# A change to a kernel

A Trainium2 kernel in raw Bass. Each change is traced through the code before it is run; then its result is given, and at the end why.

## The inputs

From the reference program:

~~~python
kernel_name = 'mk_conv_preact_d1_conv_nchw64_r2_bae7de'
_drawn_inputs = setup_inputs
def setup_inputs(seed: int=0):
    np.random.seed(seed)
    _w = jnp.asarray
    def _rec_inputs():
        import jax
        import jax.numpy as jnp
        _gk = jax.random.key(seed)
        x = -9.26e-05 + 0.9999 * jax.random.normal(jax.random.fold_in(_gk, 1), (16, 32, 96, 96), jnp.float32)
        return x
    x = _rec_inputs()
    def _L0_conv_setup():
        import jax, jax.numpy as jnp
        import numpy as np
        NUM_FEAT = 32
        N_EXPERTS = 7
        RES_SCALE = 1.0
        def _conv2d_same(x_nchw, w_oihw, b):
            y = jax.lax.conv_general_dilated(x_nchw, w_oihw, window_strides=(1, 1), padding='SAME', dimension_numbers=('NCHW', 'OIHW', 'NCHW'))
            return y + b[None, :, None, None]
        key = jax.random.key(seed)
        ks = jax.random.split(key, 12)
        B, C, H, W = (16, NUM_FEAT, 96, 96)
        s = 0.05
        inp = {'x': jax.random.normal(ks[0], (B, C, H, W), jnp.float32), 'conv1_w': jax.random.normal(ks[1], (C, C, 3, 3), jnp.float32) * s, 'conv1_b': jax.random.normal(ks[2], (C,), jnp.float32) * s, 'conv2_w': jax.random.normal(ks[3], (C, C, 3, 3), jnp.float32) * s, 'conv2_b': jax.random.normal(ks[4], (C,), jnp.float32) * s, 'experts_w1': jax.random.normal(ks[5], (N_EXPERTS, C, C, 3, 3), jnp.float32) * s, 'experts_b1': jax.random.normal(ks[6], (N_EXPERTS, C), jnp.float32) * s, 'experts_w2': jax.random.normal(ks[7], (N_EXPERTS, C, C, 3, 3), jnp.float32) * s, 'experts_b2': jax.random.normal(ks[8], (N_EXPERTS, C), jnp.float32) * s, 'gate_w': jax.random.normal(ks[9], (N_EXPERTS, C), jnp.float32) * (1.0 / np.sqrt(C)), 'gate_b': jax.random.normal(ks[10], (N_EXPERTS,), jnp.float32) * 0.01}
        return inp
    _L0_conv_all = _L0_conv_setup()
    _L0_conv_in = {k: v for k, v in _L0_conv_all.items() if k in ('conv1_w', 'conv1_b', 'conv2_w', 'conv2_b', 'experts_w1', 'experts_b1', 'experts_w2', 'experts_b2', 'gate_w', 'gate_b')}
    del _L0_conv_all
    return {'x': x, 'L0_conv_conv1_w': _L0_conv_in['conv1_w'], 'L0_conv_conv1_b': _L0_conv_in['conv1_b'], 'L0_conv_conv2_w': _L0_conv_in['conv2_w'], 'L0_conv_conv2_b': _L0_conv_in['conv2_b'], 'L0_conv_experts_w1': _L0_conv_in['experts_w1'], 'L0_conv_experts_b1': _L0_conv_in['experts_b1'], 'L0_conv_experts_w2': _L0_conv_in['experts_w2'], 'L0_conv_experts_b2': _L0_conv_in['experts_b2'], 'L0_conv_gate_w': _L0_conv_in['gate_w'], 'L0_conv_gate_b': _L0_conv_in['gate_b']}
def setup_inputs(seed=0):
    import zlib
    import numpy as np
    out = dict(_drawn_inputs(seed))
    spreads = {}
    factors = {'L0_conv_conv1_b': 3.598,
     'L0_conv_experts_b1': 8.0,
     'L0_conv_experts_b2': 5.905,
     'L0_conv_gate_w': 64.0,
     'L0_conv_gate_b': 36.976}
    for name, (base, spread) in spreads.items():
        noise = np.random.default_rng([zlib.crc32(name.encode()), seed]).standard_normal(out[name].shape)
        drawn = base * np.exp(spread * noise) if base else spread * noise
        out[name] = jnp.asarray(drawn.astype(out[name].dtype))
    for name, factor in factors.items():
        out[name] = (out[name] * factor).astype(out[name].dtype)
    return out
~~~

## The kernel

This version passes the check below. Parts that the changes do not touch are left out, as marked.

~~~python
from contextlib import ExitStack
import concourse.bass as bass
from concourse import mybir
F32 = mybir.dt.float32
F16 = mybir.dt.float16
ALU = mybir.AluOpType
ACT = mybir.ActivationFunctionType
AX_X = mybir.AxisListType.X
P = 128
EPS = 1e-5
WS = 16.0
HS = 0.25
STRAIGHT, CROSSED = 0, 1
HI, LO = 0, 1
PRODUCTS = ((HI, HI), (HI, LO), (LO, HI))
WSETS = 3
# ... lines 17 to 23 stand in the diff
        self.i, self.c = i, c
    def plus(self, n):
        return Sample(self.i, self.c + n)
    @property
    def number(self):
        return self.i * RING + self.c
    @property
    def parity(self):
        return self.c % 2
    @property
    def ring(self):
        return self.c % RING
    @property
    def lap(self):
        return self.i + self.c // RING
    def known(self, value):
        return isinstance(self.i, int) and self.number == value
    def at_least(self, value):
        if not isinstance(self.i, int):
            assert self.c >= value or self.c + (LAPS - 1) * RING < value
        return self.c >= value
def build(nc, x, w1, b1, w2, b2, ew1, eb1, ew2, eb2, gw, gb, out):
    N, C, H, W = x.shape
    E = ew1.shape[0]
    G = P // C
    NB = H // G
    NS = NB + 1
    RP = W + 2
    GRP = 5
    SPG = NS // GRP
    PIX = NB * W
    TAPS = 3 * 2 * C
    E1 = E + 1
    assert G == 4 and NS == GRP * SPG and SPG * W <= 512 and E1 == 8
    STAT = 6
    SC = PIX // STAT
    LOAD = 16 * G
    STORE = 2 * LOAD
    ctx = ExitStack()
    with ctx:
        def sb(name, shape, dt=F32):
            return ctx.enter_context(nc.sbuf_tensor(name, shape, dt))
        def sem(name):
            return ctx.enter_context(nc.semaphore(name))
        img = [sb(f"img{i}", [P, NB, W]) for i in range(RING)]
        xh = [sb(f"xh{i}", [P, NB, W]) for i in range(2)]
        a1 = [sb(f"a1_{i}", [P, 2, NB, RP], F16) for i in range(2)]
        c1 = [sb(f"c1_{i}", [P, 2, NS, RP], F16) for i in range(2)]
# ... lines 72 to 76 left out
        bank = sb("bank", [P, E1, 2, TAPS + 1])
        mix = sb("mix", [P, 2, 2, TAPS + 1])
        wts = [[sb(f"wts{i}_{k}", [P, 2, 2, TAPS], F16) for k in range(2)] for i in range(WSETS)]
# ... lines 80 to 82 left out
        ident = sb("ident", [P, P])
        pick = sb("pick", [P, C])
        same = sb("same", [P, P])
# ... lines 86 to 90 left out
        stats = [sb(f"stats{i}", [P, STAT, 6]) for i in range(RING)]
        mv = [sb(f"mv{i}", [P, 2]) for i in range(RING)]
        col = [sb(f"col{i}", [P, 16]) for i in range(RING)]
# ... lines 94 to 96 left out
        gate = [sb(f"gate{i}", [P, E]) for i in range(RING)]
        NUMBER, VEPS, NMEAN, RSTD, NBIAS, RS1, RB, B1, POOLED, NMAX, ESUM, RSUM, MEAN, VAR, SCALED, B2 = range(16)
        pg = [ctx.enter_context(nc.psum_tensor(f"pg{i}", [P, 512], F32)) for i in range(GRP)]
        pstat = ctx.enter_context(nc.psum_tensor("pstat", [P, 512], F32))
        pgate = ctx.enter_context(nc.psum_tensor("pgate", [P, 512], F32))
# ... lines 102 to 108 stand in the diff
        w_in = [sem(f"w_in{v}") for v in range(2)]
        s_in = sem("s_in")
        ident_ok = sem("ident_ok")
        table_ok = sem("table_ok")
        pads_ok = sem("pads_ok")
# ... lines 114 to 117 left out
        wt_ps = sem("wt_ps")
        wt_act = sem("wt_act")
        wt_dve = sem("wt_dve")
# ... lines 121 to 123 left out
        coef_ok = sem("coef_ok")
        xh_ok = sem("xh_ok")
        hi1_ok = sem("hi1_ok")
        lo1_ok = sem("lo1_ok")
        gwp_ok = sem("gwp_ok")
        gate_ps = sem("gate_ps")
        logit_ok = sem("logit_ok")
        expo_ok = sem("expo_ok")
        bias_ok = sem("bias_ok")
        mix_step = sem("mix_step")
        mix_ok = sem("mix_ok")
        whi_ok = sem("whi_ok")
        w_ok = sem("w_ok")
        res_ok = sem("res_ok")
        conv1_ps = sem("conv1_ps")
        hid_ok = sem("hid_ok")
        lo2_ok = sem("lo2_ok")
        conv2_ps = sem("conv2_ps")
        fin_ok = sem("fin_ok")
        dve_link = sem("dve_link")
# ... lines 144 to 150 left out
                self.eng.wait_ge(self.sem, self.base + self.n)
        def halves(t):
            return t[0:P // 2], t[P // 2:P]
        def g_parity(s, g):
# ... lines 155 to 160 stand in the diff
                assert t.c >= first and t.c + (LAPS - 1) * RING < N
                step(t, *args)
            elif first <= t.number < N:
                step(t, *args)
        def schedule(slot, eng, begin, first, last, link=None, per_slot=0):
# ... lines 166 to 168 left out
            with eng.Fori(0, LAPS) as i:
                if link:
                    link.base, link.n = i * (per_slot * RING) + start, 0
                for c in range(RING):
                    slot(Sample(i, first + c))
                if link:
                    assert link.n == per_slot * RING, link.n
            if link:
# ... lines 177 to 182 stand in the diff
            xv = x.rearrange("n c (k g) w -> n g c k w", g=G)
            ov = out.rearrange("n c (k g) w -> n g c k w", g=G)
            def load(t):
                if early(t):
                    for arrived, b0 in ((x_half[t.ring], 0), (x_in[t.ring], NB // 2)):
                        for g in range(G):
                            sp.dma_start(img[t.ring][g * C:(g + 1) * C, b0:b0 + NB // 2, :],
                                         xv[t.number, g, :, b0:b0 + NB // 2, :]).then_inc(arrived, 16)
                    return
                if not isinstance(t.i, int) or t.at_least(RING):
                    sp.wait_ge(stored[t.ring], STORE * (t.lap + 1))
                for g in range(G):
                    sp.dma_start(img[t.ring][g * C:(g + 1) * C, :, :],
                                 xv[t.number, g]).then_inc(x_in[t.ring], 16)
            def store(t, half):
# ... lines 198 to 201 left out
                for g0, g1 in pieces:
                    b0, b1 = g0 * SPG, min(g1 * SPG, NB)
                    sp.wait_ge(fin_ok, t.number * GRP + g1)
                    for g in range(G):
# ... lines 206 to 228 stand in the diff
        @block.tensor
        def _(pe):
            pe.wait_ge(ident_ok, 1)
            def transpose_table():
                pe.wait_ge(small_ok, 1)
                nc.tensor.transpose(pset[:, 0:32], small[:, :, :].rearrange("p g c -> p (g c)"),
                                    ident[0:32, 0:32]).then_inc(table_ps, 1)
            def transpose_kernels(n):
# ... lines 237 to 255 stand in the diff
            def gather_rows(t):
                pe.wait_ge(mv_ok, t.number + 1)
                nc.tensor.matmul(pstat[:, 0:3 * G], same[:, :],
                                 triples[t.parity][:, :, :].rearrange("p g a -> p (g a)"),
                                 start=True, stop=True).then_inc(rows_ps, 1)
            def logits(t):
                pe.wait_ge(gwp_ok, t.number + 1)
                if not t.known(0):
                    pe.wait_ge(logit_ok, t.number)
                nc.tensor.matmul(pgate[:, 0:E], ones[:, :], gwp[t.ring][:, :],
# ... lines 266 to 273 stand in the diff
                                pg[g][side * 64:side * 64 + 64, at:at + nb * W].rearrange("p (b w) -> p b w", w=W),
                                wts[s.c % WSETS][kind][:, v, weight, kw * 64:(kw + 1) * 64],
                                tile[:, image, b0:b0 + nb, kw:kw + W],
# ... lines 277 to 279 left out
            def conv1_sides(s, g):
                lo = g * SPG
                skip = 1 if g == 0 else 0
                return ((STRAIGHT, a1[s.parity], lo - 1 + skip, SPG - skip, skip * W),
# ... lines 284 to 314 stand in the diff
                    pe.wait_ge(hid_ok, (s.number + 1) * GRP + g + 1)
                n = min(SPG, NB - g * SPG)
# ... lines 317 to 336 stand in the diff
                run(conv1_group, s, 0, 2, 1)
# ... lines 338 to 344 stand in the diff
                run(conv2_group, s, -1, 0, 2)
                run(conv2_group, s, -1, 0, 3)
                run(conv2_group, s, -1, 0, 4)
            schedule(slot, pe, 1, 2, 16)
        @block.scalar
        def _(act):
            def load_kernels():
                for v, ew, bw in ((0, ew1, w1), (1, ew2, w2)):
                    kernels = ew.rearrange("e o c h w -> (e o) (c h w)")
                    act.dma_start(natural[:, v, 0, :], kernels[0:P, :]).then_inc(w_in[v], 16)
                    act.dma_start(natural[0:(E - 4) * C, v, 1, :], kernels[P:E * C, :]).then_inc(w_in[v], 16)
                    act.dma_start(natural[(E - 4) * C:P, v, 1, :],
                                  bw.rearrange("o c h w -> o (c h w)")).then_inc(w_in[v], 16)
            def copy_kernels(n):
                v, eg, part = n // 4, n // 2 % 2, n % 2
# ... lines 360 to 393 stand in the diff
                               mix[:, E % 2, :, 0:TAPS]).then_inc(whi_ok, 1)
            def hidden(s, g):
                c = col[s.ring]
                act.wait_ge(conv1_ps, s.number * GRP + g + 1)
                if not (s.known(0) and g < 2):
                    act.wait_ge(lo2_ok, s.number * GRP + g - 1)
                if g == 0 and s.at_least(2):
                    act.wait_ge(conv2_ps, (s.number - 1) * GRP)
                elif g == 0:
                    act.wait_ge(pads_ok, 2)
                j0, j1 = g * SPG, (g + 1) * SPG
                for o in (hid[g_parity(s, g)][:, :, :], a2[s.parity][:, HI, j0:j1, 1:1 + W]):
                    last = nc.scalar.activation(
                        o, pg[g][:, 0:SPG * W].rearrange("p (b w) -> p b w", w=W), ACT.Relu,
                        bias=c[:, B1:B1 + 1], scale=HS / WS)
                last.then_inc(hid_ok, 1)
            def cross2(t, half):
                if half == 1:
                    act.wait_ge(rim_ok, 2 * t.number + 1)
                else:
                    act.wait_ge(lo2_ok, (t.number + 1) * GRP)
                    if t.at_least(2):
                        act.wait_ge(conv2_ps, (t.number - 1) * GRP)
                d, a = (halves(k[t.parity])[half].rearrange("p a b w -> p a (b w)").bitcast(F32) for k in (c2, a2))
                first = (1 - half) * RP // 2
                last = nc.scalar.copy(d, a[:, :, first:first + NB * RP // 2])
# ... lines 420 to 438 stand in the diff
                run(hidden, s, 0, 0, 2)
                run(hidden, s, 0, 0, 3)
                run(normalise, s, 2, 2)
                run(hidden, s, 0, 0, 4)
                run(weights_high, s, 1, 2)
                run(high_part, s, 2, 2)
# ... lines 445 to 467 stand in the diff
                nc.vector.tensor_scalar(triples[t.parity][:, :, 2], row[:, 1, :], mv[t.ring][:, 1:2], None,
                                        ALU.mult).then_inc(mv_ok, 1)
            def channel_moments(t):
                c = col[t.ring]
                dve.wait_ge(rows_ps, t.number + 1)
                nc.vector.tensor_copy(c[:, NUMBER:NUMBER + 1], pstat[:, 0:1])
                link(nc.vector.bn_aggr(c[:, MEAN:VAR + 1], pstat[:, 0:3 * G]))
                nc.vector.tensor_scalar(c[:, NMEAN:NMEAN + 1], c[:, MEAN:MEAN + 1], -1.0, None, ALU.mult)
                nc.vector.tensor_scalar(c[:, VEPS:VEPS + 1], c[:, VAR:VAR + 1], EPS, None,
                                        ALU.add).then_inc(veps_ok, 1)
            def softmax_in(t):
                c = col[t.ring]
                dve.wait_ge(gate_ps, t.number + 1)
                link(nc.vector.scalar_tensor_tensor(out=logit[t.ring][:, :], in0=pgate[:, 0:E],
                                                    scalar=1.0 / G, in1=gbias[:, :],
                                                    op0=ALU.mult, op1=ALU.add))
                nc.vector.tensor_reduce(c[:, NMAX:NMAX + 1], logit[t.ring][:, :], AX_X, ALU.max,
                                        negate=True).then_inc(logit_ok, 1)
            def softmax_out(t):
                c = col[t.ring]
                dve.wait_ge(expo_ok, t.number + 1)
                link(nc.vector.reciprocal(c[:, RSUM:RSUM + 1], c[:, ESUM:ESUM + 1]))
# ... lines 490 to 512 stand in the diff
                for a, b in ((0, 1), (1, 0)):
                    last = nc.vector.tensor_copy(halves(cr)[a].rearrange("p v a b -> p (v a b)"),
                                                 halves(st)[b].rearrange("p v a b -> p (v a b)"))
                last.then_inc(w_ok, 1)
            def hidden_low(s, g):
                dve.wait_ge(hid_ok, s.number * GRP + g + 1)
                j0, j1 = g * SPG, (g + 1) * SPG
                nc.vector.tensor_tensor(a2[s.parity][:, LO, j0:j1, 1:1 + W], hid[g_parity(s, g)][:, :, :],
                                        a2[s.parity][:, HI, j0:j1, 1:1 + W], ALU.subtract).then_inc(lo2_ok, 1)
            def clear_rim(s, g):
                dve.wait_ge(lo2_ok, s.number * GRP + g + 1)
                p0, j = (P - 2 * C, 0) if g == 0 else (P - C, NS - 1)
                nc.vector.memset(a2[s.parity][p0:p0 + C, :, j, 1:1 + W], 0.0).then_inc(rim_ok, 1)
            def finish(s, g):
                dve.wait_ge(conv2_ps, s.number * GRP + g + 1)
                if g == 0:
                    dve.wait_ge(res_ok, s.number + 1)
                b0, b1 = g * SPG, min((g + 1) * SPG, NB)
                r = img[s.ring][:, b0:b1, :]
                nc.vector.scalar_tensor_tensor(
                    out=r, in0=pg[g][:, 0:(b1 - b0) * W].rearrange("p (b w) -> p b w", w=W),
                    scalar=1.0 / (WS * HS), in1=r, op0=ALU.mult, op1=ALU.add).then_inc(fin_ok, 1)
            def repeat_table():
                dve.wait_ge(s_in, 16 * 6)
                link(nc.vector.tensor_copy(small[:, 1, :], small[:, 0, :]))
                nc.vector.tensor_copy(small[:, 2:4, :], small[:, 0:2, :]).then_inc(small_ok, 1)
            def pad_kernels(v):
                dve.wait_ge(w_in[v], 16 * 3)
                for eg in range(2):
                    last = nc.vector.tensor_copy(padded[:, v, eg, :, 1:4, :],
                                             natural[:, v, eg, :].rearrange("p (c h w) -> p w h c", c=C, h=3))
                last.then_inc(padded_ok[v], 1)
            def row_constants():
# ... lines 546 to 551 left out
                for i in range(2):
                    last = nc.vector.tensor_copy(triples[i][:, :, 0], row[:, 1, :])
                link(last)
            def copy_table():
                dve.wait_ge(table_ps, 1)
                link(nc.vector.tensor_copy(table[:, :], pset[:, 0:3 * E + 2]))
                nc.vector.tensor_scalar(bank[:, :, :, TAPS:].rearrange("p e v a -> p v (e a)"),
                                        table[:, E:].rearrange("p (v e) -> p v e", v=2), WS, None,
                                        ALU.mult).then_inc(table_ok, 1)
            def copy_kernels(n):
                v, eg, part = n // 4, n // 2 % 2, n % 2
# ... lines 563 to 614 stand in the diff
                run(hidden_low, s, 0, 0, 0)
                run(aggregate, s, 2, 2)
                run(clear_rim, s, 0, 0, 0)
# ... lines 618 to 640 left out
        def _(pool):
# ... lines 642 to 653 left out
            nc.gpsimd.dma_start(gbias[:, :], gb.rearrange("(a e) -> a e", a=1).to_broadcast([P, E])).then_inc(s_in, 16)
            for straight, shifted in ((a1, c1), (a2, a2)):
                for i in range(2):
                    link(nc.gpsimd.memset(straight[i][:, :, :, 0:RP:RP - 1], 0.0))
                    last = nc.gpsimd.memset(shifted[i][:, :, 0:NS:NS - 1, :], 0.0)
                last.then_inc(pads_ok, 1)
            def coefficients(t):
# ... lines 661 to 663 left out
                nc.gpsimd.tensor_tensor(c[:, NBIAS:NBIAS + 1], c[:, NMEAN:NMEAN + 1], c[:, RSTD:RSTD + 1],
                                        ALU.mult).then_inc(coef_ok, 1)
# ... lines 666 to 668 left out
                link(nc.gpsimd.tensor_tensor(c[:, POOLED:POOLED + 1], c[:, SCALED:SCALED + 1],
                                             c[:, NBIAS:NBIAS + 1], ALU.add))
                if t.known(0):
# ... lines 672 to 687 stand in the diff
                link(nc.gpsimd.tensor_tensor(c[:, RB:RB + 1], c[:, B2:B2 + 1], c[:, NBIAS:NBIAS + 1], ALU.add))
            def residual(t):
                c = col[t.ring]
                for b0, b1 in ((0, NB // 2), (NB // 2, NB)):
                    last = nc.gpsimd.tensor_scalar(img[t.ring][:, b0:b1, :], img[t.ring][:, b0:b1, :],
# ... lines 693 to 707 stand in the diff
    import numpy as _np
    import concourse.bacc as _bacc
    from concourse import mybir as _mybir
# ... lines 711 to 722 left out
~~~

## The check

Each version is built for the chip and then run in the instruction-level simulator with its race detector on. The run must end, and the outputs must be finite and agree with the reference within bounds. A version can fail by a data race, a semaphore race, a deadlock, NaN or inf, wrong values, a read of memory that it has not written, or a refusal by the build. The simulator fills memory that was never written with NaN and refuses most reads of bytes that still belong to an earlier tile.

## Change 1, to the kernel above

~~~diff
--- before.py
+++ after.py
@@ -17,7 +17,7 @@
 RING = 6
 LAPS = 2
 EARLY = 2
-WARM = 7
+WARM = 8
 PARTS = 4
 class Sample:
     def __init__(self, i, c):
@@ -102,7 +102,11 @@
         pset = ctx.enter_context(nc.psum_tensor("pset", [P, 512], F32))
         x_in = [sem(f"x_in{i}") for i in range(RING)]
         crossed1 = [sem(f"crossed1_{i}") for i in range(RING)]
-        crossed1_high = [sem(f"crossed1_high{i}") for i in range(EARLY)]
+        crossed1_high = [[sem(f"crossed1_high{i}_{h}") for h in range(2)] for i in range(EARLY)]
+        crossed1_low = [sem(f"crossed1_low{i}") for i in range(EARLY)]
+        hi_half = sem("hi_half")
+        xh_half = sem("xh_half")
+        lo_half = sem("lo_half")
         crossed2 = sem("crossed2")
         stored = [sem(f"stored{i}") for i in range(RING)]
         x_half = [sem(f"x_half{i}") for i in range(EARLY)]
@@ -155,6 +159,10 @@
             return (s.c * GRP + g) % 2
         def early(t):
             return isinstance(t.i, int) and t.number < EARLY
+        def weight_sets(t, v=1):
+            return 2 * t.number + v + 1 if early(t) else t.number + EARLY + 1
+        def half_rows(h):
+            return h * NB // 2, (h + 1) * NB // 2
         def run(step, s, offset, first, *args):
             t = s.plus(offset)
             if not isinstance(t.i, int):
@@ -177,6 +185,8 @@
                 link.base, link.n = start + per_slot * RING * LAPS, 0
             for s in range(first + RING * LAPS, last + 1):
                 slot(Sample(0, s))
+        def kernels_ps(n):
+            return pg[n] if n < 4 else (pg[4], pset)[n % 2]
         block = ctx.enter_context(nc.Block())
         @block.sync
         def _(sp):
@@ -206,23 +216,41 @@
                         sp.dma_start(ov[t.number, g, :, b0:b1, :],
                                      img[t.ring][g * C:(g + 1) * C, b0:b1, :]).then_inc(stored[t.ring], 16)
             def cross1(t):
-                if early(t):
-                    parts = ((hi1_ok, HI, LO, crossed1_high[t.ring]), (lo1_ok, LO, 2, crossed1[t.ring]))
+                sp.wait_ge(lo1_ok, t.number + 1)
+                for half, d0 in ((0, 0), (1, 1)):
+                    sp.dma_start(halves(c1[t.parity])[half][:, :, d0:d0 + NB, :].rearrange("p a b w -> p a (b w)"),
+                                 halves(a1[t.parity])[half].rearrange("p a b w -> p a (b w)")
+                                 ).then_inc(crossed1[t.ring], 16)
+            def cross1_early(t, part, h):
+                b0, b1 = half_rows(h)
+                if part == HI:
+                    sp.wait_ge((hi_half, hi1_ok)[h], t.number + 1)
+                    done = crossed1_high[t.ring][h]
                 else:
-                    parts = ((lo1_ok, HI, 2, crossed1[t.ring]),)
-                for ready, p0, p1, done in parts:
-                    sp.wait_ge(ready, t.number + 1)
-                    for half, d0 in ((0, 0), (1, 1)):
-                        sp.dma_start(halves(c1[t.parity])[half][:, p0:p1, d0:d0 + NB, :].rearrange("p a b w -> p a (b w)"),
-                                     halves(a1[t.parity])[half][:, p0:p1].rearrange("p a b w -> p a (b w)")
-                                     ).then_inc(done, 16)
+                    sp.wait_ge((lo_half, lo1_ok)[h], t.number + 1)
+                    done = (crossed1_low[t.ring], crossed1[t.ring])[h]
+                for half in range(2):
+                    sp.dma_start(halves(c1[t.parity])[half][:, part, half + b0:half + b1, :].rearrange("p b w -> p (b w)"),
+                                 halves(a1[t.parity])[half][:, part, b0:b1, :].rearrange("p b w -> p (b w)")
+                                 ).then_inc(done, 16)
             load(Sample(0, 0))
+            load(Sample(0, 1))
+            cross1_early(Sample(0, 0), HI, 0)
+            cross1_early(Sample(0, 0), HI, 1)
+            load(Sample(0, 2))
+            cross1_early(Sample(0, 0), LO, 0)
+            cross1_early(Sample(0, 0), LO, 1)
+            cross1_early(Sample(0, 1), HI, 0)
+            cross1_early(Sample(0, 1), HI, 1)
+            load(Sample(0, 3))
+            cross1_early(Sample(0, 1), LO, 0)
+            cross1_early(Sample(0, 1), LO, 1)
             def slot(s):
-                run(load, s, 2, 1)
-                run(cross1, s, 0, 0)
+                run(load, s, 2, 4)
+                run(cross1, s, 0, 2)
                 run(store, s, -2, 0, 0)
                 run(store, s, -2, 0, 1)
-            schedule(slot, sp, -2, 2, 17)
+            schedule(slot, sp, 2, 2, 17)
             for b in range(RING):
                 images = len(range(b, N, RING)) + (2 if b == (N - 1) % RING else 1)
                 sp.wait_ge(stored[b], STORE * images)
@@ -237,19 +265,23 @@
                 v, eg, part = n // 4, n // 2 % 2, n % 2
                 if n % 4 == 0:
                     pe.wait_ge(padded_ok[v], 1)
-                if n >= 4:
-                    pe.wait_ge(wt_act if n % 2 == 0 else wt_dve, (n - 4) // 2 + 1)
+                if n == 5:
+                    pe.wait_ge(table_ok, 1)
+                elif n == 6:
+                    pe.wait_ge(wt_act, 3)
+                elif n == 7:
+                    pe.wait_ge(wt_dve, 3)
                 for j in range(3):
                     kw, row = divmod(part * 3 + j, 2)
                     last = nc.tensor.transpose(
-                        pg[n % 4][:, j * P:(j + 1) * P],
+                        kernels_ps(n)[:, j * P:(j + 1) * P],
                         padded[:, v, eg, kw, 1 - row:5 - row, :].rearrange("p h c -> p (h c)"),
                         ident[:, :])
                 last.then_inc(wt_ps, 1)
             def warm_up():
-                pe.wait_ge(whi_ok, 1)
+                pe.wait_ge(wt_dve, 2)
                 for _ in range(WARM):
-                    nc.tensor.matmul(pset[:, P:2 * P], ident[:, :], same[:, :], start=True, stop=True)
+                    nc.tensor.matmul(pg[3][:, 0:P], ident[:, :], same[:, :], start=True, stop=True)
             def wait_low_part(s):
                 pe.wait_ge(lo1_ok, s.number + 1)
                 pe.wait_ge(crossed1[s.ring], 32 * (s.lap + 1))
@@ -266,8 +298,6 @@
                                  start=True, stop=True).then_inc(gate_ps, 1)
             def products(v, s, g, pairs, *sides):
                 for image, weight in pairs:
-                    if early(s) and v == 0 and g == 0 and image == LO:
-                        wait_low_part(s)
                     for kw in range(3):
                         for side, (kind, tile, b0, nb, at) in enumerate(sides):
                             last = nc.tensor.matmul(
@@ -284,31 +314,36 @@
                         (CROSSED, c1[s.parity], lo, SPG, 0))
             def conv1_group(s, g):
                 if g == 0:
-                    pe.wait_ge(w_ok, s.number + 1)
-                    if early(s):
-                        pe.wait_ge(crossed1_high[s.ring], 32)
+                    pe.wait_ge(w_ok, weight_sets(s))
+                    wait_low_part(s)
+                pe.wait_ge(fin_ok, (s.number - 2) * GRP + g + 1)
+                products(0, s, g, PRODUCTS, *conv1_sides(s, g)).then_inc(conv1_ps, 1)
+            def early_conv1(s, g, part):
+                if part == HI:
+                    if g == 0:
+                        pe.wait_ge(w_ok, weight_sets(s, 0))
+                        pe.wait_ge(crossed1_high[s.ring][0], 32)
+                    elif g == 2:
+                        pe.wait_ge(crossed1_high[s.ring][1], 32)
+                    if s.known(0):
+                        pe.wait_ge(wt_act, 4 if g == GRP - 1 else 2)
                     else:
+                        pe.wait_ge(hid_ok, g + 1)
+                    products(0, s, g, PRODUCTS[:2], *conv1_sides(s, g))
+                else:
+                    if g == 0:
+                        pe.wait_ge(lo_half, s.number + 1)
+                        pe.wait_ge(crossed1_low[s.ring], 32)
+                    elif g == 2:
                         wait_low_part(s)
-                if s.at_least(2):
-                    pe.wait_ge(fin_ok, (s.number - 2) * GRP + g + 1)
-                else:
-                    pe.wait_ge(hid_ok, g + 1)
-                products(0, s, g, PRODUCTS, *conv1_sides(s, g)).then_inc(conv1_ps, 1)
-            def first_conv1():
-                s = Sample(0, 0)
-                pe.wait_ge(w_ok, 1)
-                pe.wait_ge(crossed1_high[0], 32)
-                pe.wait_ge(wt_act, 4)
-                pe.wait_ge(wt_dve, 4)
-                for g in range(GRP):
-                    products(0, s, g, PRODUCTS[:2], *conv1_sides(s, g))
-                for g in range(GRP):
                     products(0, s, g, PRODUCTS[2:], *conv1_sides(s, g)).then_inc(conv1_ps, 1)
             def conv2_group(s, g):
                 if g == 0:
                     pe.wait_ge(lo2_ok, (s.number + 1) * GRP)
                     pe.wait_ge(crossed2, s.number + 1)
                     pe.wait_ge(rim_ok, 2 * (s.number + 1))
+                    if early(s):
+                        pe.wait_ge(w_ok, weight_sets(s, 1))
                 if s.at_least(N - 1):
                     pe.wait_ge(fin_ok, (s.number - 1) * GRP + g + 1)
                 else:
@@ -317,20 +352,30 @@
                 products(1, s, g, PRODUCTS,
                       (CROSSED, c2[s.parity], g * SPG, n, 0),
                       (STRAIGHT, a2[s.parity], g * SPG + 1, n, 0)).then_inc(conv2_ps, 1)
-            for n in range(8):
+            for n in range(4):
                 transpose_kernels(n)
             gather_rows(Sample(0, 0))
             transpose_table()
             logits(Sample(0, 0))
+            transpose_kernels(4)
+            transpose_kernels(5)
+            warm_up()
+            early_conv1(Sample(0, 0), 0, HI)
+            early_conv1(Sample(0, 0), 1, HI)
+            transpose_kernels(6)
+            transpose_kernels(7)
+            early_conv1(Sample(0, 0), 2, HI)
             gather_rows(Sample(0, 1))
+            for g in range(3, GRP):
+                early_conv1(Sample(0, 0), g, HI)
             logits(Sample(0, 1))
-            warm_up()
-            first_conv1()
-            conv1_group(Sample(0, 1), 0)
+            for g in range(GRP):
+                early_conv1(Sample(0, 0), g, LO)
+            for g in range(GRP):
+                early_conv1(Sample(0, 1), g, HI)
             gather_rows(Sample(0, 2))
-            conv1_group(Sample(0, 1), 1)
-            conv1_group(Sample(0, 1), 2)
-            conv1_group(Sample(0, 1), 3)
+            for g in range(GRP):
+                early_conv1(Sample(0, 1), g, LO)
             logits(Sample(0, 2))
             def slot(s):
                 run(conv1_group, s, 0, 2, 0)
@@ -338,7 +383,7 @@
                 run(conv1_group, s, 0, 2, 2)
                 run(conv1_group, s, 0, 2, 3)
                 run(gather_rows, s, 2, 3)
-                run(conv1_group, s, 0, 1, 4)
+                run(conv1_group, s, 0, 2, 4)
                 run(conv2_group, s, -1, 0, 0)
                 run(conv2_group, s, -1, 0, 1)
                 run(logits, s, 2, 3)
@@ -360,34 +405,43 @@
                 act.wait_ge(wt_ps, n + 1)
                 nc.scalar.mul(bank[:, 4 * eg:4 * eg + 4, v, part * 96:part * 96 + 96]
                               .rearrange("p e (j o) -> p e j o", j=3),
-                              pg[n % 4][:, 0:3 * P].rearrange("p (j e o) -> p e j o", j=3, e=4),
+                              kernels_ps(n)[:, 0:3 * P].rearrange("p (j e o) -> p e j o", j=3, e=4),
                               WS).then_inc(wt_act, 1)
+            def normal_rows(t, b0, b1):
+                c = col[t.ring]
+                return nc.scalar.activation(xh[t.parity][:, b0:b1, :], img[t.ring][:, b0:b1, :], ACT.Identity,
+                                            bias=c[:, NBIAS:NBIAS + 1], scale=c[:, RSTD:RSTD + 1])
             def normalise(t):
-                c = col[t.ring]
                 act.wait_ge(coef_ok, t.number + 1)
-                if t.at_least(2):
-                    act.wait_ge(lo1_ok, t.number - 1)
-                nc.scalar.activation(xh[t.parity][:, :, :], img[t.ring][:, :, :], ACT.Identity,
-                                     bias=c[:, NBIAS:NBIAS + 1], scale=c[:, RSTD:RSTD + 1]).then_inc(xh_ok, 1)
+                act.wait_ge(lo1_ok, t.number - 1)
+                normal_rows(t, 0, NB).then_inc(xh_ok, 1)
+            def normalise_early(t, h):
+                normal_rows(t, *half_rows(h)).then_inc((xh_half, xh_ok)[h], 1)
             def high_rows(t, b0, b1):
                 c = col[t.ring]
                 return nc.scalar.activation(a1[t.parity][:, HI, b0:b1, 1:1 + W], img[t.ring][:, b0:b1, :],
                                             ACT.Identity, bias=c[:, NBIAS:NBIAS + 1], scale=c[:, RSTD:RSTD + 1])
             def high_part(t):
                 act.wait_ge(coef_ok, t.number + 1)
-                if t.at_least(2):
-                    act.wait_ge(conv1_ps, (t.number - 1) * GRP)
-                else:
+                act.wait_ge(conv1_ps, (t.number - 1) * GRP)
+                high_rows(t, 0, NB).then_inc(hi1_ok, 1)
+            def high_early(t, h):
+                if h == 0:
+                    act.wait_ge(coef_ok, t.number + 1)
                     act.wait_ge(pads_ok, 1)
-                high_rows(t, 0, NB).then_inc(hi1_ok, 1)
+                high_rows(t, *half_rows(h)).then_inc((hi_half, hi1_ok)[h], 1)
             def exponentials(t):
                 act.wait_ge(logit_ok, t.number + 1)
                 c = col[t.ring]
                 nc.scalar.activation(expo[t.ring][:, :], logit[t.ring][:, :], ACT.Exp,
                                      bias=c[:, NMAX:NMAX + 1],
                                      accum_out=c[:, ESUM:ESUM + 1]).then_inc(expo_ok, 1)
+            def weights_high_early(t, v):
+                act.wait_ge(mix_ok, weight_sets(t, v))
+                nc.scalar.copy(wts[t.c % WSETS][STRAIGHT][:, v, HI, :],
+                               mix[:, E % 2, v, 0:TAPS]).then_inc(whi_ok, 1)
             def weights_high(t):
-                act.wait_ge(mix_ok, t.number + 1)
+                act.wait_ge(mix_ok, weight_sets(t))
                 if t.at_least(WSETS):
                     act.wait_ge(conv2_ps, (t.number - WSETS + 1) * GRP)
                 nc.scalar.copy(wts[t.c % WSETS][STRAIGHT][:, :, HI, :],
@@ -420,19 +474,34 @@
                 if half == 1:
                     last.then_inc(crossed2, 1)
             load_kernels()
-            for n in range(0, 8, 2):
-                copy_kernels(n)
-            act.wait_ge(coef_ok, 1)
-            act.wait_ge(pads_ok, 1)
-            high_rows(Sample(0, 0), 0, NB // 2)
+            copy_kernels(0)
+            copy_kernels(2)
+            high_early(Sample(0, 0), 0)
             exponentials(Sample(0, 0))
-            high_rows(Sample(0, 0), NB // 2, NB).then_inc(hi1_ok, 1)
-            normalise(Sample(0, 0))
-            weights_high(Sample(0, 0))
+            high_early(Sample(0, 0), 1)
+            normalise_early(Sample(0, 0), 0)
+            weights_high_early(Sample(0, 0), 0)
+            normalise_early(Sample(0, 0), 1)
+            copy_kernels(4)
+            copy_kernels(6)
+            high_early(Sample(0, 1), 0)
+            high_early(Sample(0, 1), 1)
             exponentials(Sample(0, 1))
-            high_part(Sample(0, 1))
-            normalise(Sample(0, 1))
-            weights_high(Sample(0, 1))
+            weights_high_early(Sample(0, 0), 1)
+            hidden(Sample(0, 0), 0)
+            normalise_early(Sample(0, 1), 0)
+            hidden(Sample(0, 0), 1)
+            normalise_early(Sample(0, 1), 1)
+            weights_high_early(Sample(0, 1), 0)
+            hidden(Sample(0, 0), 2)
+            hidden(Sample(0, 0), 3)
+            hidden(Sample(0, 0), 4)
+            normalise(Sample(0, 2))
+            high_part(Sample(0, 2))
+            weights_high_early(Sample(0, 1), 1)
+            cross2(Sample(0, 0), 0)
+            cross2(Sample(0, 0), 1)
+            exponentials(Sample(0, 2))
             def slot(s):
                 run(hidden, s, 0, 0, 0)
                 run(hidden, s, 0, 0, 1)
@@ -445,23 +514,28 @@
                 run(cross2, s, 0, 0, 0)
                 run(cross2, s, 0, 0, 1)
                 run(exponentials, s, 2, 2)
-            schedule(slot, act, 0, 2, 15)
+            schedule(slot, act, 1, 2, 15)
         @block.vector
         def _(dve):
             link = Link(dve, dve_link)
             nc.vector.memset(ones[:, :], 1.0)
             nc.vector.memset(padded[:, :, :, :, 0:5:4, :].rearrange("p v e k h c -> p (v e k) h c"), 0.0)
+            def bn_rows(t, j0, j1):
+                flat = img[t.ring][:, :, :].rearrange("p b w -> p (b w)")
+                for j in range(j0, j1):
+                    last = nc.vector.bn_stats(stats[t.ring][:, j, :], flat[:, j * SC:(j + 1) * SC])
+                return last
             def statistics(t):
                 if early(t):
                     dve.wait_ge(x_half[t.ring], LOAD)
-                else:
-                    dve.wait_ge(x_in[t.ring], LOAD * (t.lap + 1))
-                flat = img[t.ring][:, :, :].rearrange("p b w -> p (b w)")
-                for j in range(STAT):
-                    if early(t) and j == STAT // 2:
-                        dve.wait_ge(x_in[t.ring], LOAD)
-                    last = nc.vector.bn_stats(stats[t.ring][:, j, :], flat[:, j * SC:(j + 1) * SC])
-                link(last)
+                dve.wait_ge(x_in[t.ring], LOAD * (t.lap + 1))
+                link(bn_rows(t, 0, STAT))
+            def statistics_first(h):
+                t = Sample(0, 0)
+                dve.wait_ge((x_half, x_in)[h][t.ring], LOAD)
+                last = bn_rows(t, h * STAT // 2, (h + 1) * STAT // 2)
+                if h == 1:
+                    link(last)
             def aggregate(t):
                 link(nc.vector.bn_aggr(mv[t.ring][:, :], stats[t.ring][:, :, :].rearrange("p a b -> p (a b)")))
                 nc.vector.tensor_scalar(triples[t.parity][:, :, 1], row[:, 0, :], mv[t.ring][:, 0:1], None, ALU.mult)
@@ -490,23 +564,50 @@
                 link(nc.vector.tensor_scalar(gate[t.ring][:, 0:E], expo[t.ring][:, :], c[:, RSUM:RSUM + 1], None,
                                              ALU.mult))
             def mixture(t, e):
-                if e == 0 and t.known(0):
-                    dve.wait_ge(wt_act, 4)
-                    dve.wait_ge(table_ok, 1)
                 if e > 0:
-                    dve.wait_ge(mix_step, t.number * (E - 1) + e)
+                    dve.wait_ge(mix_step, (t.number + EARLY) * (E - 1) + e)
                 nc.vector.scalar_tensor_tensor(
                     out=mix[:, (e + 1) % 2, :, :], in0=bank[:, e, :, :], scalar=gate[t.ring][:, e:e + 1],
                     in1=bank[:, E, :, :] if e == 0 else mix[:, e % 2, :, :],
                     op0=ALU.mult, op1=ALU.add).then_inc(mix_step if e < E - 1 else mix_ok, 1)
+            def mixture_early(t, v, e):
+                if e == 0 and t.known(0):
+                    dve.wait_ge(wt_act, 2 * v + 2)
+                    dve.wait_ge(wt_dve, 2 * v + 2)
+                    dve.wait_ge(table_ok, 1)
+                if e > 0:
+                    dve.wait_ge(mix_step, (2 * t.number + v) * (E - 1) + e)
+                nc.vector.scalar_tensor_tensor(
+                    out=mix[:, (e + 1) % 2, v, :], in0=bank[:, e, v, :], scalar=gate[t.ring][:, e:e + 1],
+                    in1=bank[:, E, v, :] if e == 0 else mix[:, e % 2, v, :],
+                    op0=ALU.mult, op1=ALU.add).then_inc(mix_step if e < E - 1 else mix_ok, 1)
+            def bias(t, v):
+                c = col[t.ring]
+                mixed = mix[:, E % 2, v, TAPS:TAPS + 1]
+                if v == 0:
+                    nc.vector.tensor_scalar(c[:, B1:B1 + 1], mixed, HS / WS, None, ALU.mult)
+                else:
+                    nc.vector.tensor_scalar(c[:, B2:B2 + 1], mixed, 1.0 / WS, None, ALU.mult).then_inc(bias_ok, 1)
             def biases(t):
-                dve.wait_ge(mix_ok, t.number + 1)
-                c = col[t.ring]
-                mixed = mix[:, E % 2, :, TAPS:TAPS + 1]
-                nc.vector.tensor_scalar(c[:, B1:B1 + 1], mixed[:, 0, :], HS / WS, None, ALU.mult)
-                nc.vector.tensor_scalar(c[:, B2:B2 + 1], mixed[:, 1, :], 1.0 / WS, None, ALU.mult).then_inc(bias_ok, 1)
+                dve.wait_ge(mix_ok, weight_sets(t))
+                bias(t, 0)
+                bias(t, 1)
+            def weights_early(t, v):
+                dve.wait_ge(whi_ok, weight_sets(t, v))
+                st, cr = wts[t.c % WSETS][STRAIGHT], wts[t.c % WSETS][CROSSED]
+                link(nc.vector.tensor_tensor(st[:, v, LO, :], mix[:, E % 2, v, 0:TAPS], st[:, v, HI, :], ALU.subtract))
+                for a, b in ((0, 1), (1, 0)):
+                    last = nc.vector.tensor_copy(halves(cr)[a][:, v].rearrange("p a b -> p (a b)"),
+                                                 halves(st)[b][:, v].rearrange("p a b -> p (a b)"))
+                last.then_inc(w_ok, 1)
+            def mix_and_bias(t, v, e0, e1):
+                for e in range(e0, e1):
+                    mixture_early(t, v, e)
+                if e1 == E:
+                    dve.wait_ge(mix_ok, weight_sets(t, v))
+                    bias(t, v)
             def weights(t):
-                dve.wait_ge(whi_ok, t.number + 1)
+                dve.wait_ge(whi_ok, weight_sets(t))
                 st, cr = wts[t.c % WSETS][STRAIGHT], wts[t.c % WSETS][CROSSED]
                 link(nc.vector.tensor_tensor(st[:, :, LO, :], mix[:, E % 2, :, 0:TAPS], st[:, :, HI, :],
                                              ALU.subtract))
@@ -563,52 +664,51 @@
                 dve.wait_ge(wt_ps, n + 1)
                 ins = nc.vector.tensor_scalar(bank[:, 4 * eg:4 * eg + 4, v, part * 96:part * 96 + 96]
                                               .rearrange("p e (j o) -> p e j o", j=3),
-                                              pg[n % 4][:, 0:3 * P].rearrange("p (j e o) -> p e j o", j=3, e=4),
+                                              kernels_ps(n)[:, 0:3 * P].rearrange("p (j e o) -> p e j o", j=3, e=4),
                                               WS, None, ALU.mult)
                 ins.then_inc(wt_dve, 1)
-                if n == 7:
-                    dve.wait_ge(wt_dve, 4)
+            first, second, third = Sample(0, 0), Sample(0, 1), Sample(0, 2)
             row_constants()
+            statistics_first(0)
             pad_kernels(0)
+            statistics_first(1)
+            aggregate(first)
+            repeat_table()
             copy_kernels(1)
+            channel_moments(first)
             copy_kernels(3)
+            copy_table()
             pad_kernels(1)
+            softmax_in(first)
+            softmax_out(first)
+            mix_and_bias(first, 0, 0, E)
+            weights_early(first, 0)
             copy_kernels(5)
+            statistics(second)
+            aggregate(second)
             copy_kernels(7)
-            statistics(Sample(0, 0))
-            aggregate(Sample(0, 0))
-            repeat_table()
-            channel_moments(Sample(0, 0))
-            copy_table()
-            statistics(Sample(0, 1))
-            softmax_in(Sample(0, 0))
-            aggregate(Sample(0, 1))
-            softmax_out(Sample(0, 0))
-            mixture(Sample(0, 0), 0)
-            mixture(Sample(0, 0), 1)
-            channel_moments(Sample(0, 1))
-            for e in range(2, E):
-                mixture(Sample(0, 0), e)
-            biases(Sample(0, 0))
-            softmax_in(Sample(0, 1))
-            weights(Sample(0, 0))
-            softmax_out(Sample(0, 1))
-            for e in range(E):
-                mixture(Sample(0, 1), e)
-            biases(Sample(0, 1))
-            weights(Sample(0, 1))
-            statistics(Sample(0, 2))
-            aggregate(Sample(0, 2))
-            hidden_low(Sample(0, 0), 0)
-            channel_moments(Sample(0, 2))
-            clear_rim(Sample(0, 0), 0)
-            hidden_low(Sample(0, 0), 1)
-            hidden_low(Sample(0, 0), 2)
-            hidden_low(Sample(0, 0), 3)
-            hidden_low(Sample(0, 0), 4)
-            clear_rim(Sample(0, 0), GRP - 1)
+            channel_moments(second)
+            mix_and_bias(first, 1, 0, 5)
+            softmax_in(second)
+            mix_and_bias(first, 1, 5, E)
+            softmax_out(second)
+            mix_and_bias(second, 0, 0, E)
+            hidden_low(first, 0)
+            weights_early(second, 0)
+            weights_early(first, 1)
+            statistics(third)
+            hidden_low(first, 1)
+            aggregate(third)
+            clear_rim(first, 0)
+            hidden_low(first, 2)
+            channel_moments(third)
+            hidden_low(first, 3)
+            hidden_low(first, 4)
+            clear_rim(first, GRP - 1)
+            mix_and_bias(second, 1, 0, E)
+            softmax_in(third)
+            weights_early(second, 1)
             statistics(Sample(0, 3))
-            softmax_in(Sample(0, 2))
             def slot(s):
                 run(finish, s, -2, 0, 4)
                 run(statistics, s, 2, 4)
@@ -672,16 +772,20 @@
                     pool.wait_ge(table_ok, 1)
                 nc.gpsimd.tensor_tensor(gwp[t.ring][:, :], table[:, 0:E],
                                         c[:, POOLED:POOLED + 1].to_broadcast([P, E]), ALU.mult).then_inc(gwp_ok, 1)
-            def low_part(t, q0, q1):
-                for q in range(q0, q1):
+            def low_part(t):
+                for q in range(PARTS):
                     b0, b1 = q * NB // PARTS, (q + 1) * NB // PARTS
-                    if q == 0:
+                    if early(t) and q < PARTS // 2:
+                        pool.wait_ge(hi_half, t.number + 1)
+                        pool.wait_ge(xh_half, t.number + 1)
+                    elif q == (PARTS // 2 if early(t) else 0):
                         pool.wait_ge(hi1_ok, t.number + 1)
                         pool.wait_ge(xh_ok, t.number + 1)
                     last = nc.gpsimd.tensor_tensor(a1[t.parity][:, LO, b0:b1, 1:1 + W], xh[t.parity][:, b0:b1, :],
                                                    a1[t.parity][:, HI, b0:b1, 1:1 + W], ALU.subtract)
-                if q1 == PARTS:
-                    last.then_inc(lo1_ok, 1)
+                    if early(t) and q == PARTS // 2 - 1:
+                        last.then_inc(lo_half, 1)
+                last.then_inc(lo1_ok, 1)
             def residual_bias(t):
                 c = col[t.ring]
                 pool.wait_ge(bias_ok, t.number + 1)
@@ -693,15 +797,18 @@
                                                    c[:, RS1:RS1 + 1], c[:, RB:RB + 1], ALU.mult, ALU.add)
                 last.then_inc(res_ok, 1)
             coefficients(Sample(0, 0))
+            low_part(Sample(0, 0))
             coefficients(Sample(0, 1))
-            low_part(Sample(0, 0), 0, PARTS)
-            low_part(Sample(0, 1), 0, PARTS)
+            residual_bias(Sample(0, 0))
+            low_part(Sample(0, 1))
+            residual(Sample(0, 0))
+            coefficients(Sample(0, 2))
             def slot(s):
                 run(residual_bias, s, 0, 0)
-                run(low_part, s, 1, 2, 0, PARTS)
+                run(low_part, s, 1, 2)
                 run(coefficients, s, 2, 2)
                 run(residual, s, 0, 0)
-            schedule(slot, pool, 0, 2, 15, link, 4)
+            schedule(slot, pool, 1, 2, 15, link, 4)
 _INS = ["x"] + [f"L0_conv_{n}" for n in ("conv1_w", "conv1_b", "conv2_w", "conv2_b", "experts_w1", "experts_b1",
                                          "experts_w2", "experts_b2", "gate_w", "gate_b")]
 def kernel(**inputs):
~~~

### Trace

1. Hunks in order.
- `WARM` becomes 8.
- Semaphores: `crossed1_high[i][h]`, `crossed1_low`, `hi_half`, `xh_half`, `lo_half`.
- Helpers: `weight_sets`, `half_rows`, `kernels_ps`.
- SP: early crossing in four pieces per sample; loads 0 to 3 are explicit; the schedule begins at 2.
- PE: kernel transposes use pg[0..3], pg[4] and pset; warm-up goes to pg[3]; `early_conv1` is split HI/LO for samples 0 and 1.
- ACT: half-image steps, weights per v, slot 0 written out.
- DVE: mixture, bias and weights per v; new prologue order.
- Pool: `low_part` signals its first half; slot 0 written out.

2. Weight counters. With E = 7, `weight_sets` gives 1, 2, 3, 4 for (0,v0), (0,v1), (1,v0), (1,v1), and 5 for sample 2. `mix_ok` rises on DVE in order first v0, first v1, second v0, second v1. ACT raises `whi_ok` in that same order. But DVE issues `weights_early(first, 0)`, `weights_early(second, 0)`, `weights_early(first, 1)`, `weights_early(second, 1)`. So `w_ok` = 2 means (1,v0), not (0,v1). Can PE use wrong weights? `early_conv1(second, 0, HI)` waits for 3, by which time (1,v0) is done. `conv2_group` of sample 0 waits for only 2, but runs in slot 1, behind that wait for 3 on PE, so (0,v1) is written. Conv2 of sample 1 runs on PE behind conv1 of sample 2, which waits for 5, after four early increments. The swap is harmless.

3. `mix` reuse. E%2 = 1, and mixture e=0 writes plane 1. Does second v0 overwrite what first v0 still needs? `weights_early(first, 0)` waits for `whi_ok` 1, so ACT has read it, and its own read is linked; both precede the second mixture. Plane v1 is rewritten only by `mix_and_bias(second, 1, 0, E)`, after `weights_early(first, 1)`. Sample 2's mixture follows `weights_early(second, 1)`. `mix_step`: bases 0, 6, 12, 18 in issue order, and sample 2 uses (2+2)*6 = 24. The split 0..5, 5..7 keeps the sequence. Counts agree.

4. Removed bank waits. `mixture_early(first, v, 0)` waits for `wt_act` and `wt_dve` at 2v+2, so 2/2 for kernels 0 to 3 and 4/4 for 4 to 7, plus `table_ok`. That replaces the deleted waits, including the one after n == 7.

5. PSUM banks. Kernels 0 to 3 use pg[0..3]; 4 and 6 use pg[4], read by ACT alone; 5 and 7 use pset, read by DVE alone. Kernel 5 overwrites the table transpose in pset: it waits for `table_ok`, raised after `copy_table` read it. Kernel 6 waits for `wt_act` 3 (copies 0, 2, 4), kernel 7 for `wt_dve` 3 (1, 3, 5). Warm-up writes pg[3] after `wt_dve` 2, so copy 3 is over. First conv: `wt_act` 2 frees pg[0] and pg[2], `wt_dve` 2 frees pg[1] and pg[3], and g=4 waits for `wt_act` 4. Every PE write to a bank with an outside reader is ordered, as the Trainium skill's PSUM page demands by bank.

6. Open accumulation. HI products of five groups stay open until LO. Between them come kernels 6 and 7 (pg[4], pset), then pstat and pgate. Does kernel 6 clear pg[4]'s bits? It runs before HI of g=4, so no group is open there. The start/stop lines are left out; the split at `PRODUCTS[:2]` was already used by `first_conv1`. Row 0 of pg[0] on side 0 is skipped by `skip`, but kernel 0's transpose wrote columns 0..383 there, so it holds finite data; conv2's straight side reads a2 from row 1, and `cross2` half 0 starts at row 1.

7. Half rows. NB = 24, so half 0 is rows 0..11. Group 0 reads a1 rows 0..3 and c1 rows 0..4; group 1 reads a1 4..8 and c1 5..9; group 2 reads a1 9..13 and c1 10..14. First-half DMAs fill c1 0..11 on one partition half and 1..12 on the other, with row 0 of the latter a pad. Groups 0 and 1 are covered; group 2 waits for the second half in both HI and LO. Each wait is 32 from exactly two DMAs. The DMA page counts only the full 16 per DMA, and 32 needs both. `crossed1[0]` gets 32 from LO half 1, then 32 at lap 1, matching `32 * (s.lap + 1)`.

8. Pool half signal. `low_part` q=0,1 cover rows 0..11 after `hi_half` and `xh_half`; `lo_half` rises after q=1; q=2 waits for `hi1_ok` and `xh_ok`. `residual(first)` overwrites img[0] after that, so ACT's reads are over. ACT's `normalise_early` has no coefficient wait, but `high_early(t, 0)` waited earlier on the same queue.

9. Reuse at sample 2. `normalise` waits for `lo1_ok` 1, freeing xh[0]; `high_part` waits for `conv1_ps` 5, which follows PE's waits on all crossing DMAs of sample 0. triples[0] is rewritten after `channel_moments(first)` saw `rows_ps` 1; `mv_ok` 2 and 3 follow the preceding pstat reads. B1 is written before `weights_early(s, 0)` on DVE, and PE's `w_ok` wait leads to `conv1_ps`.

10. Is there a cycle? PE stands at `gather_rows(third)` behind HI of sample 1, whose g=4 needs `hid_ok` 5. ACT's `hidden(first, 4)` needs `lo2_ok` 3, meaning `hidden_low` 0, 1, 2. DVE issues all three before `channel_moments(third)`, which needs that gather. Open. Earlier: ACT's `weights_high_early(first, 0)` needs DVE's mixture, which needs `wt_act` 2, already given; `copy_kernels(6)` needs PE past g0, g1 HI, which need `w_ok` 1 and SP's first crossing. DVE's `channel_moments(second)` needs PE past g2 HI, also ready. `weights_early(second, 0)` needs `whi_ok` 3, which stands behind `hidden(first, 1)`, free of any `lo2_ok` wait.

11. Further on: `softmax_in(third)` needs PE's LO of sample 1, so `low_part(second)`, whose inputs ACT produced earlier. ACT's `normalise(third)` needs Pool's third coefficients, fed by `channel_moments(third)`. SP's load 3 has no wait. All progress.

12. Slot coverage. SP begins at 2 with loads from t=4 and crossings from 2; ACT and Pool preambles hold slot 0's steps; PE's group 4 of sample 1 moved out. The symbolic bounds hold: t.c is 4 for load and 2 for cross1. The head of `schedule` is left out; the bounds it gets fit these steps.

13. Weighing. No fault follows. The riskiest access is conv2 of sample 0 on (0,v1) weights behind a wait of 2; it is closed by `early_conv1(second, 0, HI)` waiting for `w_ok` 3 earlier on PE. The forecast is a pass, with residual doubt in the unseen start flags and schedule head.

Verdict before the run: it passes the check (chance of passing: 88 in 100).

### Result

The version passed the check. It also gave the right result on a Trainium2 chip.

## Why change 1 passed

A near version failed with a data race:

~~~text
PsumBankConflict: PSUM bank conflict (core 0): DVE READ(pgate) and the earlier PE WRITE(pgate) both use PSUM bank 6, partitions 0-31, and nothing orders them: the earlier instruction is PE instruction #24 and engine DVE is only synchronized with PE instructions through #15.
Prior Instruction I-628 :  PE Matmult out=[dt.float32@pgate_set+384:[[512, 128], [1, 128]]] in=[dt.float32@ident_set:[[128, 128], [1, 128]], dt.float32@padded_set+1632:[[1920, 128], [1, 128]]] start_tensor_calc=True stop_tensor_calc=True is_transpose=True tile_size=(128, 128) tile_position=(0, 0)  update:S[wt_ps]++1
[cut]
~~~

From that version to this one:

~~~diff
--- before.py
+++ after.py
@@ -187,5 +187,5 @@
                 slot(Sample(0, s))
         def kernels_ps(n):
-            return pg[n] if n < 4 else (pg[4], pset[:, P:], pgate[:, P:], pstat[:, P:])[n - 4]
+            return pg[n] if n < 4 else (pg[4], pset)[n % 2]
         block = ctx.enter_context(nc.Block())
         @block.sync
@@ -266,4 +266,10 @@
                 if n % 4 == 0:
                     pe.wait_ge(padded_ok[v], 1)
+                if n == 5:
+                    pe.wait_ge(table_ok, 1)
+                elif n == 6:
+                    pe.wait_ge(wt_act, 3)
+                elif n == 7:
+                    pe.wait_ge(wt_dve, 3)
                 for j in range(3):
                     kw, row = divmod(part * 3 + j, 2)
@@ -321,5 +327,5 @@
                         pe.wait_ge(crossed1_high[s.ring][1], 32)
                     if s.known(0):
-                        pe.wait_ge(wt_act, 3 if g == GRP - 1 else 2)
+                        pe.wait_ge(wt_act, 4 if g == GRP - 1 else 2)
                     else:
                         pe.wait_ge(hid_ok, g + 1)
@@ -352,9 +358,12 @@
             transpose_table()
             logits(Sample(0, 0))
-            for n in range(4, 8):
-                transpose_kernels(n)
+            transpose_kernels(4)
+            transpose_kernels(5)
             warm_up()
-            for g in range(3):
-                early_conv1(Sample(0, 0), g, HI)
+            early_conv1(Sample(0, 0), 0, HI)
+            early_conv1(Sample(0, 0), 1, HI)
+            transpose_kernels(6)
+            transpose_kernels(7)
+            early_conv1(Sample(0, 0), 2, HI)
             gather_rows(Sample(0, 1))
             for g in range(3, GRP):
@@ -675,7 +684,7 @@
             mix_and_bias(first, 0, 0, E)
             weights_early(first, 0)
+            copy_kernels(5)
             statistics(second)
             aggregate(second)
-            copy_kernels(5)
             copy_kernels(7)
             channel_moments(second)
~~~

The place most likely to break is where kernel transposes 4 to 7 land in PSUM. Here `kernels_ps` returns `pg[n] if n < 4 else (pg[4], pset)[n % 2]`, so pgate and pstat receive no kernel transposes. The two shared banks carry waits: `table_ok` 1 before kernel 5 (pset, after `copy_table`), `wt_act` 3 before kernel 6 (pg[4]) and `wt_dve` 3 before kernel 7 (pset).

In the near version kernel 6 went to `pgate[:, P:]`, after the logits. Its third transpose starts at column 128 + 2*128 = 384, which is the printed `pgate_set+384`. Counting from 1, PE instructions 1 to 12 are kernels 0 to 3, 13 the gather, 14 the table, 15 the logits, 22 to 24 kernel 6. The only printed DVE read of pgate, in `softmax_in`, waits on `gate_ps`, reaching only #15; #24 was unordered with it.

The deciding rule is on the PSUM page and in the message: engines must be ordered per bank × quadrant, even at disjoint columns. Now pgate is written only by `logits`, which waits on `logit_ok` from the second sample on. The new order (kernels 6 and 7 after HI of groups 0 and 1, `copy_kernels(5)` earlier) also meets the new waits.

The trace in hindsight. Step 5 decided it: it placed kernels 4 and 6 in pg[4] and 5 and 7 in pset, and quoted the waits on `table_ok`, `wt_act` 3 and `wt_dve` 3 that separate them. It did not walk pgate by name; the printed `pe.wait_ge(logit_ok, t.number)` keeps that bank ordered. Step 2's recount holds: `w_ok` 3 covers (0,v0), (1,v0) and (0,v1). Step 6 rested on the left-out start and stop flags, and step 12 on the left-out head of `schedule`. The simulator pass settles both doubts for this run, and the chip run gave the right result.

To carry over. When a prologue moves transposes into other PSUM banks, list for each bank every engine that reads it, and find the wait that orders each new PE write with those reads, disjoint columns included.
